# A change to a kernel

A Trainium2 kernel in raw Bass. Each change is traced through the code before it is run; then its result is given, and at the end why.

## The inputs

From the reference program:

~~~python
kernel_name = 'mk_early_fusion_d1_tok_img1024_r4_230333'
~~~

The reference program's inputs, by name, type and shape:

~~~text
x: float32 [64, 3, 96, 96]
txt: float32 [64, 32, 256]
L0_tok_W_lin: float32 [256, 768]
L0_tok_b_lin: float32 [256]
L0_tok_class_token: float32 [1, 1, 256]
L0_tok_position_embeddings: float32 [1, 37, 256]
L0_attn_W_dq: float32 [256, 64]
L0_attn_W_uq: float32 [64, 256]
L0_attn_q_ln_g: float32 [64]
L0_attn_q_ln_b: float32 [64]
L0_attn_W_dkv: float32 [256, 64]
L0_attn_W_ukv: float32 [64, 512]
L0_attn_kv_ln_g: float32 [64]
L0_attn_kv_ln_b: float32 [64]
L0_attn_W_o: float32 [256, 256]
L0_ffn_w12: float32 [8, 1024, 256]
L0_ffn_w3: float32 [8, 256, 512]
L0_ffn_gate_w: float32 [8, 256]
~~~

## The kernel

This version passes the check below. Parts that the changes do not touch are left out, as marked.

~~~python
import concourse.bass as bass
from concourse import mybir
from contextlib import ExitStack
P = 128
BATCH, IMG, TXT = 64, 36, 32
S = 1 + IMG + TXT
TOKENS = BATCH * S
HEAD_ROWS = 5
BODY = 32
SPLIT = P // HEAD_ROWS
BODY_TILES = BATCH * BODY // P
HEAD_TILES = -(-BATCH // SPLIT)
TOKEN_TILES = 2 * BODY_TILES + HEAD_TILES
PADDED = TOKEN_TILES * P
D = 256
F = 768
FK = F // P
DK = D // P
EMBEDDED = BODY_TILES + HEAD_TILES
HEADS, DH = 16, 16
PAIR = 2 * S
PAIRS = HEADS // 2
ROWS = 8
SLOTS = -(-S // ROWS)
KEYS = [3 * ROWS, 6 * ROWS, S]
# ... lines 26 to 31 stand in the diff
E = 8
# ... lines 33 to 38 stand in the diff
ROW = D + E
EPS = 1e-5
UNROLL = 8
MASKED = -1e30
def build(nc, patches, txt, w_lin, pos_tiled, offset_tiled, w_down, gamma, beta, w_uq, w_uk, w_uv, w_o, w_o_rows, w12, w3, out):
    fp32 = mybir.dt.float32
    i32 = mybir.dt.int32
    ALU = mybir.AluOpType
    ACT = mybir.ActivationFunctionType
    AX = mybir.AxisListType
    normed_rows = nc.dram_tensor("normed_rows", [PADDED, D], fp32, kind="Internal").ap()
    prob_rows = nc.dram_tensor("prob_rows", [PADDED, E], fp32, kind="Internal").ap()
    ctx = ExitStack()
    with ctx:
        def sem(name):
            return ctx.enter_context(nc.semaphore(name))
        def sb(stack, name, shape, dt=fp32):
            return stack.enter_context(nc.sbuf_tensor(name, shape, dt))
        def ps(stack, name, shape, dt=fp32):
            return stack.enter_context(nc.psum_tensor(name, shape, dt))
        W3 = sb(ctx, "W3", [P, E * HK * D])
        W12 = [sb(ctx, "W12_0", [P, E * 2 * HID])]
        scores_all = sb(ctx, "scores_all", [P, TOKEN_TILES, E])
        ident = sb(ctx, "ident", [P, P])
        consts_ready = sem("consts_ready")
        pads_cleared = sem("pads_cleared")
        before = sb(ctx, "before", [P, P])
# ... lines 66 to 73 left out
        store = sb(ctx, "store", [P, 4 * ROW + 3 * D])
# ... lines 75 to 78 left out
        until_gate(nc, sb, ps, sem, locals())
        route_and_experts(nc, ctx, sb, ps, sem, locals())
def until_gate(nc, sb, ps, sem, env):
    with ExitStack() as ctx:
        absorbed = sb(ctx, "absorbed", [P, PAIRS // 2, P])
        w_v = sb(ctx, "w_v", [P, P])
        w_o_sb = sb(ctx, "w_o_sb", [P, DK, ROW])
        minus_half = sb(ctx, "minus_half", [P, 2])
        zero_rows = sb(ctx, "zero_rows", [P, D])
        c_t = sb(ctx, "c_t", [P, TOKENS + ROWS])
        rows = sb(ctx, "rows", [P, TOKEN_TILES, ROW])
        c_swap = sb(ctx, "c_swap", [P, 4, SPAN])
# ... lines 91 to 97 stand in the diff
        output(nc, sb, ps, sem, env)
def after(eng, semaphore, value):
    if not (isinstance(value, int) and value <= 0):
        eng.wait_ge(semaphore, value)
def run_steps(eng, body, head, end, total, cycle=2):
    def peeled(n, count):
        body(n, n % cycle, lambda k: 0 <= n - k < count)
# ... lines 105 to 107 left out
    with eng.Fori(0, (end - head) // UNROLL) as i:
        for j in range(UNROLL):
            body(i * UNROLL + (head + j), (head + j) % cycle, lambda k: True)
# ... lines 111 to 117 left out
def tokens_of(t):
    if t < BODY_TILES:
        return t * (P // BODY), P // BODY, HEAD_ROWS, BODY
    if t < 2 * BODY_TILES:
        return (t - BODY_TILES) * (P // BODY), P // BODY, 1 + IMG, TXT
    b = (t - 2 * BODY_TILES) * SPLIT
    return b, min(SPLIT, BATCH - b), 0, HEAD_ROWS
# ... lines 125 to 127 left out
def load_swapped(sp, env, c):
    c_swap, c_t, keys_in = env["c_swap"], env["c_t"], env["keys_in"]
    for k in range(2):
        sp.dma_start(c_swap[k * PROJ:(k + 1) * PROJ, c % 4, :],
                     c_t[(1 - k) * PROJ:(2 - k) * PROJ, c * CHUNK * S:c * CHUNK * S + SPAN]).then_inc(keys_in[c % 4], 16)
# ... lines 133 to 140 stand in the diff
    for i, t in enumerate(WITH_PATCH):
        if i < BODY_TILES:
            ORDER.append(BODY_TILES + i)
        ORDER.append(t)
    PATCH_NO = {t: i for i, t in enumerate(WITH_PATCH)}
    N = len(ORDER)
    LOADS = 8
    PARTS = [1, 3, 4, 4, 4]
    PART_OF = [q for q, many in enumerate(PARTS) for _ in range(many)]
    with ExitStack() as ctx:
        patch_sb = [env["W12"][0][:, n * FK * P:(n + 1) * FK * P].rearrange("p (k t) -> p k t", k=FK) for n in range(LOADS)]
# ... lines 152 to 154 left out
        at = (FK + 4) * D
# ... lines 156 to 211 left out
        def _(sp):
            sp.dma_start(w_lin_sb[:, :, :], env["w_lin"].rearrange("(k p) d -> p k d", p=P)).then_inc(w_lin_in, 16)
            for m in range(EMBEDDED):
                if m >= LOADS:
                    sp.wait_ge(emb_mm, m - LOADS + 1)
                sp.dma_start(patch_sb[m % LOADS][:, :, :].rearrange("p k t -> p (k t)"),
                             patches[:, m * FK * P:(m + 1) * FK * P]).then_inc(patch_in[m % LOADS], 16)
                if m == 0:
                    sp.dma_start(base_sb[:, :, :], env["pos_tiled"].rearrange("(f p) d -> p f d", p=P)).then_inc(base_in, 16)
                    sp.dma_start(offset_sb[:, :, :], env["offset_tiled"].rearrange("(f p) d -> p f d", p=P)).then_inc(base_in, 16)
# ... lines 222 to 227 left out
            sp.dma_start(w_o_sb[:, :, 0:D], env["w_o"].rearrange("(k p) d -> p k d", p=P)).then_inc(later_in, 16)
            needed = [HEADS_AT, *range(5), *range(BODY_TILES, BODY_TILES + 5)]
            sp.wait_ge(c_t_cleared, 1)
            sp.wait_ge(ct_copied, max(ORDER.index(t) for t in needed) + 1)
            for c in range(4):
                load_swapped(sp, env, c)
            sp.wait_ge(later_in, 16 * 3)
        @block.gpsimd
        def _(pool):
            pool.memset(ident[:, :], 0.0).then_inc(consts_ready, 1)
            pool.memset(minus_half[:, :], -0.5).then_inc(consts_ready, 1)
            pool.memset(center[:, 1, :], -1.0 / D).then_inc(consts_ready, 1)
            pool.wait_ge(consts_ready, 3)
            pool.affine_select(out=ident[:, :], in_=ident[:, :], compare_op=ALU.not_equal, fill=1.0, base=0,
                               pattern=[[-1, P]], channel_multiplier=1).then_inc(consts_ready, 1)
            pool.memset(zero_rows[:, :], 0.0).then_inc(consts_ready, 1)
# ... lines 244 to 252 stand in the diff
                if active(2):
                    n = s - 2
                    pool.wait_ge(spread_z_done, n + 1)
                    after(pool, cn_ready, n - 1)
                    pool.tensor_tensor(rstd[n % 2][:, :], spread_z[n % 2][:, :], minus_half[:, :],
                                       ALU.pow).then_inc(rstd_done, 1)
                    pool.tensor_copy(rows[:, ORDER[n], D:ROW], z_sb[n % 3][:, P:WIDE]).then_inc(logits_kept, 1)
            steps(body)
        @block.scalar
        def _(act):
# ... lines 263 to 273 left out
            def body(s, active):
                if s == 3:
                    act.wait_ge(absorbed_done, 1)
                    act.activation(absorbed[:, :, :].rearrange("p h d -> p (h d)"), ps_absorbed[:, :],
                                   ACT.Copy).then_inc(absorbed_copied, 1)
                    act.wait_ge(gated_done, 1)
                    act.activation(w_o_sb[:, :, D:ROW], ps_gated, ACT.Copy).then_inc(gated_copied, 1)
                    act.wait_ge(affine_in, 32)
                if active(0):
                    act.wait_ge(xt_done, s + 1)
                    after(act, z_done, s - 1)
                    act.activation(x_t[s % 2][:, :, :], ps_xt[s % 2], ACT.Copy).then_inc(xt_copied, 1)
                if active(5):
                    n = s - 5
                    b, many, first, length = tokens_of(ORDER[n])
                    act.wait_ge(ct_done, n + 1)
                    by_batch = c_t[:, 0:TOKENS].rearrange("p (b s) -> p b s", s=S)
                    act.activation(by_batch[:, b:b + many, first:first + length],
                                   ps_ct[n % 2][:, 0:many * length].rearrange("p (b s) -> p b s", b=many),
                                   ACT.Identity, bias=beta_sb[:, 0:1], scale=gamma_sb[:, 0:1]).then_inc(ct_copied, 1)
                if active(1):
                    n = s - 1
                    act.wait_ge(z_copied, n + 1)
                    after(act, spread_z_done, n - 1)
                    for g in range(2):
                        act.activation(squares[n % 2][:, g, :], z_sb[n % 3][:, g * PROJ:(g + 1) * PROJ], ACT.Square,
                                       accum_out=sum_sq[n % 2][:, g:g + 1]).then_inc(squared, 1)
# ... lines 301 to 356 left out
        def _(pe):
# ... lines 358 to 365 left out
            def body(s, active):
# ... lines 367 to 372 left out
                if active(1):
# ... lines 374 to 378 left out
                    for k in range(DK):
                        mm = pe.matmul(ps_z[n % 2], x_t[n % 2][:, k, :], w_c[:, k, :], start=(k == 0), stop=(k == DK - 1))
                    mm.then_inc(z_done, 1)
                if active(5):
# ... lines 383 to 389 left out
                    pe.transpose(ps_ct[n % 2], cn[n % 3][:, :, :].rearrange("p g c -> p (g c)"),
                                 ident[:, :]).then_inc(ct_done, 1)
                if s == 2:
                    pe.wait_ge(heads_in, 32)
                    for h in range(HEADS):
                        pair, o = h // 2, h % 2
                        part = slice(pair // 2 % 2 * PROJ, (pair // 2 % 2 + 1) * PROJ)
                        at = (pair // 4 * 2 + pair % 2) * P + o * PROJ
                        mm = pe.matmul(ps_absorbed[part, at:at + PROJ], wq_heads[:, h, :], wk_heads[:, h, :],
                                       start=True, stop=True)
                    mm.then_inc(absorbed_done, 1)
                    pe.wait_ge(w_o_in, 16)
                    for k in range(DK):
                        for j in range(DK):
                            mm = pe.matmul(ps_gated[:, k, :], w_o_rows_sb[:, j, k * P:(k + 1) * P], w_c[:, j, P:WIDE],
                                           start=(j == 0), stop=(j == DK - 1))
                    mm.then_inc(gated_done, 1)
                if with_patch(s + 2):
# ... lines 408 to 411 left out
                    after(pe, emb_added, m - 1)
                    for k in range(FK):
                        mm = pe.matmul(ps_emb[m % 2], patch_sb[m % LOADS][:, k, :], w_lin_sb[:, k, :],
                                       start=(k == 0), stop=(k == FK - 1))
                    mm.then_inc(emb_mm, 1)
# ... lines 417 to 442 stand in the diff
        zero_marked, masked_done, max_done, shifted, exp_done = (
            sem("zero_marked"), sem("masked_done"), sem("max_done"), sem("shifted"), sem("exp_done"))
# ... lines 445 to 621 stand in the diff
            dve.tensor_scalar(lane_i[:, 1:2], lane_i[:, 0:1], 3, None, ALU.arith_shift_right).then_inc(lanes_made, 1)
            dve.tensor_copy(lane[:, 0:1], lane_i[:, 0:1]).then_inc(lanes_made, 1)
            dve.wait_ge(lanes_made, 2)
            dve.tensor_copy(lane[:, 1:2], lane_i[:, 1:2]).then_inc(lanes_made, 1)
            dve.wait_ge(lanes_made, 3)
            dve.scalar_tensor_tensor(lane[:, 2:3], lane[:, 1:2], -float(ROWS), lane[:, 0:1], ALU.mult,
                                     ALU.add).then_inc(lanes_made, 1)
# ... lines 629 to 668 stand in the diff
    out, rows, scores_all, minus_half, w_o_sb, o_t = (
        env[n] for n in ("out", "rows", "scores_all", "minus_half", "w_o_sb", "o_t"))
    with ExitStack() as ctx:
        iota_i = sb(ctx, "iota_i", [P, 2 * P + E + TILES + TOKEN_TILES], env["i32"])
        h_out, xn2, h_stored, xn2_stored = (env[n] for n in ("h_out", "xn2", "h_stored", "xn2_stored"))
# ... lines 674 to 678 left out
        ps_wo = [ps(ctx, f"ps_wo{n}", [P, 512])[:, 0:ROW] for n in range(4)]
# ... lines 680 to 689 left out
        def _(sp):
            for t in range(N):
                sp.wait_ge(h_out_ready, t + 1)
                sp.dma_start(out[t * P:(t + 1) * P, :], h_out[t % 4][:, 0:D]).then_inc(h_stored[t % 4], 16)
                if t >= 2:
                    sp.wait_ge(xn2_ready, t - 1)
                    sp.dma_start(normed_rows[(t - 2) * P:(t - 1) * P, :], xn2[(t - 2) % 3][:, :]).then_inc(xn2_stored[(t - 2) % 3], 16)
            for t in range(N - 2, N):
                sp.wait_ge(xn2_ready, t + 1)
                sp.dma_start(normed_rows[t * P:(t + 1) * P, :], xn2[t % 3][:, :]).then_inc(xn2_stored[t % 3], 16)
        @block.gpsimd
        def _(pool):
# ... lines 702 to 705 left out
            at = 0
# ... lines 707 to 727 left out
            def body(s, active):
                if active(3):
                    t = s - 3
                    act.wait_ge(shift2_done, t + 1)
                    after(act, xn2_stored[t % 3], 16 * (t // 3))
                    act.activation(scores_all[:, t, :], h_out[t % 4][:, D:ROW], ACT.Copy,
                                   scale=rstd2[t % 3][:, 0:1]).then_inc(gate_copied, 1)
                    act.activation(xn2[t % 3][:, :], h_out[t % 4][:, 0:D], ACT.Identity, bias=shift2[t % 2][:, 0:1],
                                   scale=rstd2[t % 3][:, 0:1]).then_inc(xn2_ready, 1)
# ... lines 737 to 747 left out
            def body(s, active):
                if active(0):
                    dve.wait_ge(wo_done, s + 1)
                    after(dve, h_stored[s % 4], 16 * (s // 4))
                    after(dve, xn2_ready, s - 3)
                    n = real_rows(s)
                    dve.tensor_tensor(h_out[s % 4][0:n, :], ps_wo[s % 4][0:n, :], rows[0:n, s, :],
                                      ALU.add).then_inc(h_out_ready, 1)
                if active(1):
                    t = s - 1
                    dve.wait_ge(stats2_done, t + 1)
                    after(dve, shift2_done, t - 2)
                    dve.bn_aggr(mv2[t % 3][:, :], stats2[t % 2][:, :]).then_inc(mv2_done, 1)
                if active(2):
                    t = s - 2
                    dve.wait_ge(rstd2_done, t + 1)
                    after(dve, xn2_ready, t - 1)
                    dve.scalar_tensor_tensor(shift2[t % 2][:, :], mv2[t % 3][:, 0:1], -1.0, rstd2[t % 3][:, :], ALU.mult,
                                             ALU.mult).then_inc(shift2_done, 1)
                if active(0):
                    dve.wait_ge(h_out_ready, s + 1)
                    dve.bn_stats(stats2[s % 2][:, :], h_out[s % 4][:, 0:D]).then_inc(stats2_done, 1)
                if active(1):
                    t = s - 1
                    dve.wait_ge(mv2_done, t + 1)
                    after(dve, rstd2_done, t - 1)
                    dve.tensor_scalar(spread2[t % 2][:, :], mv2[t % 3][:, 1:2], EPS, None, ALU.add).then_inc(spread2_done, 1)
            steps(body)
def route_and_experts(nc, outer, sb, ps, sem, env):
    fp32, i32, ALU, ACT, AX = env["fp32"], env["i32"], env["ALU"], env["ACT"], env["AX"]
    out, normed_rows, prob_rows, scores_all, ident = (
        env[n] for n in ("out", "normed_rows", "prob_rows", "scores_all", "ident"))
    tie_rank, before, real, ones, tile_no, token_f, place, trash_row, made = (
        env[n] for n in ("tie_rank", "before", "real", "ones", "tile_no", "token_f", "place", "trash_row", "made"))
    NT = TOKEN_TILES
    BUNCH = 7
    ctx = ExitStack()
    with ctx:
        W12 = [*env["W12"], sb(ctx, "W12_1", [P, E * 2 * HID])]
# ... lines 787 to 792 left out
        both = sb(ctx, "both", [P, NT, E])
# ... lines 794 to 838 left out
        weights_in = sem("weights_in")
# ... lines 840 to 856 left out
        HEAD, END, ALL = 8, TILES - 4, TILES + 2
        BUNCHES = [(t, n) for t in range(0, NT, BUNCH) for n in range(TOP)]
        def spread(table, g, width):
            t, n = BUNCHES[g]
            return table[:, n, t:t + BUNCH].unsqueeze(2).to_broadcast([P, BUNCH, width])
        def expert_of(eng, t):
            at = tile_expert_i[0:1, t:t + 1] if isinstance(t, int) else tile_expert_i[0:1, bass.ds(t, 1)]
            return eng.value_load(at, min_val=0, max_val=E - 1)
# ... lines 865 to 870 stand in the diff
        @block.gpsimd
        def _(pool):
            last_row = pool.to_reg(OUT_ROWS - 1)
            last_token = pool.to_reg(PADDED - 1)
            def gather(par, index):
# ... lines 876 to 887 left out
            def body(s, par, active):
                if active(-AHEAD):
                    known = s + AHEAD + 1 if isinstance(s, int) else pool.to_reg(s + AHEAD + 1)
                    turned = s + 1 if isinstance(s, int) else pool.to_reg(s + 1)
                    pool.wait_ge(slots_ready, 1)
                    pool.wait_ge(source_known, known)
                    pool.wait_ge(xt_done, turned)
# ... lines 895 to 922 left out
        def _(dve):
# ... lines 924 to 1010 left out
            def body(s, par, active):
# ... lines 1012 to 1018 left out
                if active(1):
# ... lines 1020 to 1023 left out
                    dve.tensor_tensor(hidden_t[1 - par][:, :, :].rearrange("p c t -> p (c t)"), gated[:, :],
                                      ps_h[1 - par][:, 1, :], ALU.mult).then_inc(hidden_ready, 1)
                if active(2):
                    t = s - 2
                    after(dve, y_added, 16 * (t - 1) if isinstance(t, int) else (t - 1) * 16)
# ... lines 1029 to 1033 left out
                    dve.wait_ge(weight_known, t + 1)
                    after(dve, y_added, 16 * (t - 1) if isinstance(t, int) else (t - 1) * 16)
                    dve.tensor_scalar(y_sb[par][:, :], ps_y[par][:, 0:D], weight[par][:, 0:1], None,
                                      ALU.mult).then_inc(y_ready, 1)
            peeled = run_steps(dve, body, HEAD, END, TILES)
            for s in range(END, ALL):
# ... lines 1040 to 1049 stand in the diff
                act.wait_ge(tile_marked, g + 1)
                after(act, bunch_added, g - 1)
                for i in range(BUNCH):
                    act.activation(at_tile[g % 2][:, i, :], in_tile[g % 2][:, i, :], ACT.Copy,
                                   scale=token_f[:, t + i:t + i + 1]).then_inc(token_marked, 1)
            act.activation(warm[0:1, 0:1], ones[0:1, 0:1], ACT.Silu)
            def body(s, par, active):
                def copy_turned():
                    act.wait_ge(xt_done, s + 1)
                    after(act, h_done, s - 1)
                    act.activation(x_t[par][:, :, :], ps_xt[:, :, :], ACT.Copy).then_inc(xt_copied, 1)
                def stage_weights():
                    expert = expert_of(act, s)
                    after(act, h_done, s - 1)
                    for k in range(DK):
                        last = act.activation(w_tile[par][:, k, :], W12[k][:, bass.ds(expert * (2 * HID), 2 * HID)], ACT.Copy)
                    last.then_inc(w_staged, 1)
                if active(0):
                    if isinstance(s, int) and s == 0:
                        stage_weights()
                        copy_turned()
                    else:
                        copy_turned()
                        stage_weights()
                if active(1):
                    act.wait_ge(gate_done, s)
# ... lines 1076 to 1082 stand in the diff
        @block.tensor
        def _(pe):
            pe.wait_ge(both_ready, 1)
            pe.wait_ge(made, 15)
            choice = both[:, :, :].rearrange("p b e -> p (b e)")
            pe.matmul(ps_prefix, before[:, :], choice, start=True, stop=True)
            pe.matmul(ps_total, ones[:, :], choice, start=True, stop=True).then_inc(prefix_done, 1)
            for g, (t, n) in enumerate(BUNCHES):
                pe.wait_ge(row_marked, g + 1)
                for i in range(BUNCH):
                    used = real_rows(t + i)
                    pe.wait_ge(token_marked, g * BUNCH + i + 1)
                    mm = pe.matmul(ps_owner, at_row[g % 2][0:used, i, :], at_tile[g % 2][0:used, i, :],
                                   start=(g == 0 and i == 0), stop=(g == len(BUNCHES) - 1 and i == BUNCH - 1))
                mm.then_inc(bunch_added, 1)
            pe.wait_ge(slots_ready, 1)
            pe.wait_ge(tile_expert_ready, 1)
            def body(s, par, active):
                if active(2):
                    down_expert = expert_of(pe, s - 2)
                if active(0):
                    pe.wait_ge(x_loaded[par], 16 * (s // 2 + 1) if isinstance(s, int) else (s - par + 2) * 8)
                    after(pe, xt_copied, s)
                    for k in range(DK):
                        mm = pe.transpose(ps_xt[:, k, :], x_in[par][:, k * P:(k + 1) * P], ident[:, :])
                    mm.then_inc(xt_done, 1)
                if active(1):
# ... lines 1110 to 1113 left out
                    for half in range(2):
                        for c in range(HK):
                            for k in range(DK):
                                mm = pe.matmul(ps_h[1 - par][:, half, c * P:(c + 1) * P],
# ... lines 1118 to 1147 left out
    half = BODY_TILES // 2
# ... lines 1149 to 1184 left out
    body, text = y[0:per].reshape(BATCH, BODY, D), y[per:2 * per].reshape(BATCH, TXT, D)
    head = y[2 * per:PADDED].reshape(HEAD_TILES, P, D)[:, 0:SPLIT * HEAD_ROWS].reshape(HEAD_TILES * SPLIT, HEAD_ROWS, D)
    return np.concatenate([head[0:BATCH], body, text], axis=1)
~~~

## The check

Each version is built for the chip and then run in the instruction-level simulator with its race detector on. The run must end, and the outputs must be finite and agree with the reference within bounds. A version can fail by a data race, a semaphore race, a deadlock, NaN or inf, wrong values, a read of memory that it has not written, or a refusal by the build. The simulator fills memory that was never written with NaN and refuses most reads of bytes that still belong to an earlier tile.

## Change 1, to the kernel above

~~~diff
--- before.py
+++ after.py
@@ -26,6 +26,7 @@
 OFFSETS = [3 * sum(KEYS[:k]) for k in range(3)]
 WIDTH = 3 * sum(KEYS)
 REACH = S + SLOTS * ROWS
+TURNED = 2 * SLOTS * P
 CHUNK = 4
 SPAN = CHUNK * S + REACH - PAIR
 PROJ = D // 4
@@ -33,6 +34,7 @@
 TOP = 2
 HID = 512
 HK = HID // P
+EARLY = 3
 TILES = (TOKENS * TOP - E) // P + E
 OUT_ROWS = PADDED + P
 WIDE = P + E
@@ -91,7 +93,6 @@
         keys_in = [sem(f"keys_in{n}") for n in range(4)]
         o_t = sb(ctx, "o_t", [P, DK, PADDED])
         v_sb = [sb(ctx, f"v_sb{n}", [S, HEADS // 2, 4, DH]) for n in range(4)]
-        p_t = [sb(ctx, f"p_t{n}", [S, SLOTS * P]) for n in range(2)]
         env = {**env, **locals()}
         front(nc, sb, ps, sem, env)
         attention(nc, sb, ps, sem, env)
@@ -133,8 +134,8 @@
 def front(nc, sb, ps, sem, env):
     ALU, ACT, AX = env["ALU"], env["ACT"], env["AX"]
     patches, txt, ident, rows, c_t = (env[n] for n in ("patches", "txt", "ident", "rows", "c_t"))
-    absorbed, w_v, w_o_sb, minus_half, o_t, v_sb, p_t, zero_rows, consts_ready = (
-        env[n] for n in ("absorbed", "w_v", "w_o_sb", "minus_half", "o_t", "v_sb", "p_t", "zero_rows", "consts_ready"))
+    absorbed, w_v, w_o_sb, minus_half, o_t, v_sb, zero_rows, consts_ready = (
+        env[n] for n in ("absorbed", "w_v", "w_o_sb", "minus_half", "o_t", "v_sb", "zero_rows", "consts_ready"))
     HEADS_AT = 2 * BODY_TILES
     WITH_PATCH = [HEADS_AT, *range(BODY_TILES // 2), HEADS_AT + 1, *range(BODY_TILES // 2, BODY_TILES), HEADS_AT + 2]
     ORDER = []
@@ -244,9 +245,7 @@
             pool.memset(c_t[:, TOKENS:TOKENS + ROWS], 0.0).then_inc(c_t_cleared, 1)
             for n in range(4):
                 pool.memset(v_sb[n][:, :, :, :], 0.0).then_inc(consts_ready, 1)
-            for n in range(2):
-                pool.memset(p_t[n][:, :], 0.0).then_inc(consts_ready, 1)
-            pool.wait_ge(consts_ready, 11)
+            pool.wait_ge(consts_ready, 9)
             pool.wait_ge(base_in, 32)
             pool.tensor_tensor(base_sb[:, :, :], base_sb[:, :, :], offset_sb[:, :, :], ALU.add).then_inc(base_ready, 1)
             def body(s, active):
@@ -417,26 +416,29 @@
             steps(body)
 def attention(nc, sb, ps, sem, env):
     ALU, ACT, AX = env["ALU"], env["ACT"], env["AX"]
-    absorbed, w_v, c_t, c_swap, keys_in, o_t, v_sb, p_t, ident = (
-        env[n] for n in ("absorbed", "w_v", "c_t", "c_swap", "keys_in", "o_t", "v_sb", "p_t", "ident"))
+    absorbed, w_v, c_t, c_swap, keys_in, o_t, v_sb, ident = (
+        env[n] for n in ("absorbed", "w_v", "c_t", "c_swap", "keys_in", "o_t", "v_sb", "ident"))
+    GROUPS = [(o, k) for o in range(2) for k in range(3)]
     with ExitStack() as ctx:
         g_sb = [sb(ctx, f"g_sb{n}", [P, 2, SLOTS, PAIRS, ROWS]) for n in range(2)]
         blocked = sb(ctx, "blocked", [P, WIDTH])
-        key_rank = sb(ctx, "key_rank", [P, WIDTH], env["i32"])
+        masked = sb(ctx, "masked", [P, 2, WIDTH])
         lane_i = sb(ctx, "lane_i", [P, 2], env["i32"])
         lane = sb(ctx, "lane", [P, 3])
-        masked = sb(ctx, "masked", [P, WIDTH])
-        probs = [*(env["store"][:, n * WIDTH:(n + 1) * WIDTH] for n in range(3)), sb(ctx, "probs3", [P, WIDTH])]
-        row_max = sb(ctx, "row_max", [P, SLOTS])
-        row_sum = sb(ctx, "row_sum", [P, SLOTS])
-        inv_sum = [sb(ctx, f"inv_sum{n}", [P, SLOTS]) for n in range(2)]
-        ps_s = [ps(ctx, f"ps_s{n}", [P, 512]) for n in range(2)]
-        ps_g = [ps(ctx, f"ps_g{n}", [P, 512])[:, 0:2 * REACH].rearrange("p (h t) -> p h t", h=2) for n in range(2)]
-        ps_pt = [ps(ctx, f"ps_pt{n}", [P, 512]) for n in range(2)]
-        ps_vo = ps(ctx, "ps_vo", [P, 2, 512])
-        ps_v = ps_vo[0:S, :, 0:P]
-        ps_o = ps_vo[:, 1, D:D + DK * SLOTS * ROWS].rearrange("p (u q) -> p u q", u=DK)
+        key_rank = sb(ctx, "key_rank", [P, WIDTH], env["i32"])
+        probs = [*(env["store"][:, n * 2 * WIDTH:(n + 1) * 2 * WIDTH].rearrange("p (o c) -> p o c", o=2) for n in range(2)),
+                 sb(ctx, "probs2", [P, 2, WIDTH])[:, :, :]]
+        p_t = [env["W12"][0][0:S, E * 2 * HID - (n + 1) * TURNED:E * 2 * HID - n * TURNED] for n in range(2)]
+        row_max = sb(ctx, "row_max", [P, 2, SLOTS])
+        row_sum = sb(ctx, "row_sum", [P, 2, SLOTS])
+        inv_sum = [sb(ctx, f"inv_sum{n}", [P, 2, SLOTS]) for n in range(2)]
+        ps_s = [ps(ctx, f"ps_s{n}", [P, 2, 512]) for n in range(2)]
+        ps_gv = ps(ctx, "ps_gv", [P, 2, 512])
+        ps_g = [ps_gv[:, k, 0:2 * REACH].rearrange("p (h t) -> p h t", h=2) for k in range(2)]
+        ps_v = ps_gv[0:S, :, 0:2 * P].rearrange("p k (i c) -> p i k c", i=2)
+        ring = [ps(ctx, f"ring{n}", [P, 512]) for n in range(2)]
         ranks_made, lanes_made, blocked_made = sem("ranks_made"), sem("lanes_made"), sem("blocked_made")
+        pt_cleared = sem("pt_cleared")
         g_done, g_copied = sem("g_done"), sem("g_copied")
         v_done, v_copied = sem("v_done"), sem("v_copied")
         scores_done = sem("scores_done")
@@ -445,177 +447,209 @@
         sum_done, inv_done, probs_ready = sem("sum_done"), sem("inv_done"), sem("probs_ready")
         pt_done, pt_copied = sem("pt_done"), sem("pt_copied")
         o_done, o_copied = sem("o_done"), sem("o_copied")
-        ALL = BATCH + 6
+        NP = BATCH // 2
         block = ctx.enter_context(nc.Block())
-        def run(eng, body):
-            for s in range(ALL):
-                body(s, s % 4, lambda k: 0 <= s - k < BATCH)
+        def run(body):
+            for s in range(NP + 4):
+                body(s, lambda k: 0 <= s - k < NP)
         def by_slot(tile, k):
-            return tile[:, OFFSETS[k]:OFFSETS[k] + 3 * KEYS[k]].rearrange("p (j c) -> p j c", j=3)
+            return tile[:, :, OFFSETS[k]:OFFSETS[k] + 3 * KEYS[k]].rearrange("p o (j c) -> p o j c", j=3)
+        def over_keys(tile, k):
+            return tile[:, :, 3 * k:3 * k + 3].unsqueeze(3).to_broadcast([P, 2, 3, KEYS[k]])
+        def turned_bank(s, r):
+            return ring[(7 * s + (r + 1 if r else 0)) % 2]
+        def sums_bank(s):
+            return ring[(7 * s + 1) % 2][:, 0:4 * SLOTS * ROWS].rearrange("p (i u q) -> p i u q", i=2, u=DK)
         @block.sync
         def _(sp):
             out, zero_rows, pads_cleared = (env[n] for n in ("out", "zero_rows", "pads_cleared"))
             W3, early_in = env["W3"], sem("early_in")
             for c in range(3, BATCH // CHUNK):
                 if c >= 4:
-                    sp.wait_ge(scores_done, (c - 3) * CHUNK)
+                    sp.wait_ge(v_done, (c - 3) * CHUNK // 2)
                     load_swapped(sp, env, c)
                 if c < 3 + E:
                     e = c - 3
                     sp.dma_start(W3[:, e * HK * D:(e + 1) * HK * D].rearrange("p (c d) -> p c d", c=HK),
                                  env["w3"][e].rearrange("(c p) d -> p c d", p=P)).then_inc(early_in, 16)
-                    sp.dma_start(env["W12"][0][:, e * 2 * HID:(e + 1) * 2 * HID],
-                                 env["w12"][e, 0:P, :]).then_inc(early_in, 16)
-            sp.wait_ge(early_in, 16 * E * 2)
+                    if e < EARLY:
+                        sp.dma_start(env["W12"][0][:, e * 2 * HID:(e + 1) * 2 * HID],
+                                     env["w12"][e, 0:P, :]).then_inc(early_in, 16)
+            sp.wait_ge(early_in, 16 * (E + EARLY))
             sp.dma_start(out[PADDED:OUT_ROWS, :], zero_rows[:, :]).then_inc(pads_cleared, 16)
             sp.wait_ge(pads_cleared, 16)
         @block.gpsimd
         def _(pool):
             pool.iota(lane_i[:, 0:1], pattern=[[0, 1]], base=0, channel_multiplier=1).then_inc(ranks_made, 1)
             for k in range(3):
-                pool.iota(by_slot(key_rank, k), pattern=[[-ROWS, 3], [1, KEYS[k]]], base=-3 * ROWS * k,
+                pool.iota(key_rank[:, OFFSETS[k]:OFFSETS[k] + 3 * KEYS[k]].rearrange("p (j c) -> p j c", j=3),
+                          pattern=[[-ROWS, 3], [1, KEYS[k]]], base=-3 * ROWS * k,
                           channel_multiplier=0).then_inc(ranks_made, 1)
-            def body(s, quarter, active):
-                par = quarter % 2
-                if active(3):
-                    b = s - 3
-                    inverted = b + 1 if isinstance(b, int) else pool.to_reg(b + 1)
-                    pool.wait_ge(inv_done, inverted)
-                    x = probs[(quarter - 3) % 4]
+            for n in range(2):
+                pool.memset(p_t[n], 0.0).then_inc(pt_cleared, 1)
+            pool.wait_ge(pt_cleared, 2)
+            def body(s, active):
+                if active(2):
+                    m = s - 2
+                    pool.wait_ge(inv_done, m + 1)
                     for k in range(3):
-                        last = pool.tensor_tensor(
-                            by_slot(x, k), by_slot(x, k),
-                            inv_sum[1 - par][:, 3 * k:3 * k + 3].unsqueeze(2).to_broadcast([P, 3, KEYS[k]]), ALU.mult)
+                        last = pool.tensor_tensor(by_slot(probs[m % 3], k), by_slot(probs[m % 3], k),
+                                                  over_keys(inv_sum[m % 2], k), ALU.mult)
                     last.then_inc(probs_ready, 1)
-            run(pool, body)
+            run(body)
         @block.scalar
         def _(act):
-            def body(s, quarter, active):
-                par = quarter % 2
-                def copy_projected(k):
-                    act.wait_ge(g_done, s + 1)
-                    if k == 0 and par == 0:
-                        after(act, scores_done, s - 2)
-                    h = 4 * par + 2 * k
-                    for a in range(2):
+            def body(s, active):
+                def copy_projected(half):
+                    act.wait_ge(g_done, 2 * s + half + 1)
+                    if half == 0:
+                        after(act, scores_done, s - 1)
+                    for k in range(2):
+                        h = 4 * half + 2 * k
+                        for a in range(2):
+                            last = act.activation(
+                                g_sb[s % 2][:, a, :, h:h + 2, :].rearrange("p j h q -> p h j q"),
+                                ps_g[k][:, :, a * S:a * S + SLOTS * ROWS].rearrange("p h (j q) -> p h j q", q=ROWS),
+                                ACT.Copy)
+                    last.then_inc(g_copied, 1)
+                def copy_turned(r):
+                    m, (o, k) = s - 3, GROUPS[r]
+                    act.wait_ge(pt_done, 6 * m + r + 1)
+                    if r == 0:
+                        after(act, o_done, m - 1)
+                        if m == 0:
+                            act.wait_ge(pt_cleared, 2)
+                    at = (o * SLOTS + 3 * k) * P
+                    act.activation(p_t[m % 2][0:KEYS[k], at:at + 3 * P], turned_bank(s, r)[0:KEYS[k], 0:3 * P],
+                                   ACT.Copy).then_inc(pt_copied, 1)
+                if active(0):
+                    copy_projected(0)
+                if active(2):
+                    m = s - 2
+                    act.wait_ge(shifted, m + 1)
+                    act.activation(probs[m % 3], probs[m % 3], ACT.Exp, scale=float(DH) ** -0.5).then_inc(exp_done, 1)
+                if active(3):
+                    copy_turned(0)
+                if active(0):
+                    copy_projected(1)
+                if active(4):
+                    m = s - 4
+                    act.wait_ge(o_done, m + 1)
+                    sums = sums_bank(s)
+                    places = [(2 * BODY_TILES + b // SPLIT) * P + b % SPLIT * HEAD_ROWS for b in (2 * m, 2 * m + 1)]
+                    if places[1] == places[0] + HEAD_ROWS:
+                        act.activation(
+                            o_t[:, :, places[0]:places[0] + 2 * HEAD_ROWS].rearrange("p u (i r) -> p i u r", i=2),
+                            sums[:, :, :, 0:HEAD_ROWS], ACT.Copy)
+                    else:
+                        for i in range(2):
+                            act.activation(o_t[:, :, places[i]:places[i] + HEAD_ROWS], sums[:, i, :, 0:HEAD_ROWS], ACT.Copy)
+                    by_kind = o_t[:, :, 0:2 * BODY_TILES * P].rearrange("p u (g b r) -> p u g b r", g=2, r=BODY)
+                    for i in range(2):
+                        last = act.activation(by_kind[:, :, :, 2 * m + i, :],
+                                              sums[:, i, :, HEAD_ROWS:S].rearrange("p u (g r) -> p u g r", g=2), ACT.Copy)
+                    last.then_inc(o_copied, 1)
+                if active(3):
+                    m = s - 3
+                    copy_turned(1)
+                    act.wait_ge(v_done, m + 1)
+                    after(act, o_done, m - 1)
+                    for i in range(2):
                         last = act.activation(
-                            g_sb[quarter // 2][:, a, :, h:h + 2, :].rearrange("p j h q -> p h j q"),
-                            ps_g[k][:, :, a * S:a * S + SLOTS * ROWS].rearrange("p h (j q) -> p h j q", q=ROWS), ACT.Copy)
-                    last.then_inc(g_copied, 1)
-                def copy_turned(k):
-                    b = s - 5
-                    act.wait_ge(pt_done, 3 * b + k + 1)
-                    if k == 0:
-                        after(act, o_done, b - 1)
-                    act.activation(p_t[b % 2][0:KEYS[k], 3 * k * P:(3 * k + 3) * P],
-                                   ps_pt[(b + k) % 2][0:KEYS[k], 0:3 * P], ACT.Copy).then_inc(pt_copied, 1)
-                if active(5):
-                    copy_turned(0)
-                    copy_turned(1)
-                if active(0):
-                    copy_projected(0)
-                    copy_projected(1)
-                if active(2):
-                    b = s - 2
-                    act.wait_ge(v_done, b + 1)
-                    after(act, o_done, b - 3)
-                    act.activation(v_sb[b % 4][:, :, 0:4:3, :].rearrange("p (k g) i d -> p k g i d", k=2),
-                                   ps_v.rearrange("p k (g i d) -> p k g i d", i=2, d=DH), ACT.Copy).then_inc(v_copied, 1)
-                if active(5):
-                    copy_turned(2)
-                if active(3):
-                    b = s - 3
-                    act.wait_ge(shifted, b + 1)
-                    x = probs[b % 4]
-                    act.activation(x[:, :], x[:, :], ACT.Exp, scale=float(DH) ** -0.5).then_inc(exp_done, 1)
-                if active(5):
-                    b = s - 5
-                    act.wait_ge(o_done, b + 1)
-                    at = (2 * BODY_TILES + b // SPLIT) * P + b % SPLIT * HEAD_ROWS
-                    act.activation(o_t[:, :, at:at + HEAD_ROWS], ps_o[:, :, 0:HEAD_ROWS], ACT.Copy)
-                    by_kind = o_t[:, :, 0:2 * BODY_TILES * P].rearrange("p u (g b r) -> p u g b r", g=2, r=BODY)
-                    act.activation(by_kind[:, :, :, b, :], ps_o[:, :, HEAD_ROWS:S].rearrange("p u (g r) -> p u g r", g=2),
-                                   ACT.Copy).then_inc(o_copied, 1)
-            run(act, body)
+                            v_sb[2 * (m % 2) + i][:, :, 0:4:3, :].rearrange("p (k g) i d -> p k g i d", k=2),
+                            ps_v[:, i, :, :].rearrange("p k (g i d) -> p k g i d", i=2, d=DH), ACT.Copy)
+                    last.then_inc(v_copied, 1)
+                    for r in range(2, 6):
+                        copy_turned(r)
+            run(body)
         @block.tensor
         def _(pe):
-            def body(s, quarter, active):
-                par = quarter % 2
+            def keys_of(b, o, width):
+                if o:
+                    return c_t[PROJ:P, b * S:b * S + width]
+                at = b % CHUNK * S
+                return c_swap[0:PROJ, b // CHUNK % 4, at:at + width]
+            def body(s, active):
+                def project(half):
+                    b = 2 * s
+                    if half == 0:
+                        if b % CHUNK == 0:
+                            pe.wait_ge(keys_in[b // CHUNK % 4], 32 * (b // (4 * CHUNK) + 1))
+                        after(pe, v_copied, s - 3)
+                    after(pe, g_copied, 2 * s + half)
+                    at = b % CHUNK * S
+                    for h in range(2):
+                        pe.matmul(ps_g[0][:, h, :], absorbed[0:PROJ, 2 * half + h, :], c_t[0:PROJ, b * S:b * S + REACH],
+                                  start=True, stop=True)
+                        mm = pe.matmul(ps_g[1][:, h, :], absorbed[PROJ:P, 2 * half + h, :],
+                                       c_swap[PROJ:P, b // CHUNK % 4, at:at + REACH], start=True, stop=True)
+                    mm.then_inc(g_done, 1)
                 def scores():
-                    b, buf = s - 2, (quarter - 2) % 4 // 2
-                    pe.wait_ge(g_copied, s * 2 - 2 if b % 2 else s * 2)
-                    after(pe, masked_done, b - 1)
+                    m = s - 1
+                    pe.wait_ge(g_copied, 2 * m + 2)
+                    after(pe, masked_done, m - 1)
                     for j in range(SLOTS):
                         k = j // 3
                         col = OFFSETS[k] + (j % 3) * KEYS[k]
-                        for o in range(2):
+                        for i, o in ((0, 0), (1, 1), (1, 0), (0, 1)):
                             half = slice(o * PROJ, (o + 1) * PROJ)
-                            mm = pe.matmul(ps_s[par][half, col:col + KEYS[k]],
-                                           g_sb[buf][half, par, j, :, :].rearrange("p h q -> p (h q)"),
-                                           keys_of(b, o, KEYS[k]), start=True, stop=True)
+                            mm = pe.matmul(ps_s[m % 2][i * PROJ:(i + 1) * PROJ, o, col:col + KEYS[k]],
+                                           g_sb[m % 2][half, i, j, :, :].rearrange("p h q -> p (h q)"),
+                                           keys_of(2 * m + i, o, KEYS[k]), start=True, stop=True)
                     mm.then_inc(scores_done, 1)
-                def keys_of(b, o, width):
-                    if o:
-                        return c_t[PROJ:P, b * S:b * S + width]
-                    at = b % CHUNK * S
-                    return c_swap[0:PROJ, b // CHUNK % 4, at:at + width]
-                def project():
-                    if s % CHUNK == 0:
-                        pe.wait_ge(keys_in[s // CHUNK % 4], 32 * (s // (4 * CHUNK) + 1))
-                    pair = s - par
-                    at = pair % CHUNK * S
-                    after(pe, g_copied, 2 * s)
-                    for h in range(2):
-                        pe.matmul(ps_g[0][:, h, :], absorbed[0:PROJ, 2 * par + h, :], c_t[0:PROJ, pair * S:pair * S + REACH],
-                                  start=True, stop=True)
-                        mm = pe.matmul(ps_g[1][:, h, :], absorbed[PROJ:P, 2 * par + h, :],
-                                       c_swap[PROJ:P, pair // CHUNK % 4, at:at + REACH], start=True, stop=True)
-                    mm.then_inc(g_done, 1)
-                def values():
-                    b = s - 2
-                    after(pe, v_copied, b)
-                    after(pe, o_copied, b - 3)
-                    for k in range(2):
-                        mm = pe.matmul(ps_v[:, k, :], keys_of(b, k, S), w_v[k * PROJ:(k + 1) * PROJ, :], start=True, stop=True)
-                    mm.then_inc(v_done, 1)
-                def turn(k):
-                    b = s - 5
-                    if k == 0:
-                        pe.wait_ge(probs_ready, b + 1)
-                    after(pe, pt_copied, 3 * b + k - 1)
+                def turn(r):
+                    m, (o, k) = s - 3, GROUPS[r]
+                    if r == 0:
+                        pe.wait_ge(probs_ready, m + 1)
+                        after(pe, pt_copied, 6 * m - 1)
+                    elif r == 2:
+                        after(pe, o_copied, m)
+                    else:
+                        pe.wait_ge(pt_copied, 6 * m + max(r - 1, 1))
                     for j in range(3):
                         at = OFFSETS[k] + j * KEYS[k]
-                        mm = pe.transpose(ps_pt[(b + k) % 2][0:KEYS[k], j * P:(j + 1) * P],
-                                          probs[b % 4][:, at:at + KEYS[k]], ident[:, :])
+                        mm = pe.transpose(turned_bank(s, r)[0:KEYS[k], j * P:(j + 1) * P],
+                                          probs[m % 3][:, o, at:at + KEYS[k]], ident[:, :])
                     mm.then_inc(pt_done, 1)
+                def values():
+                    m = s - 3
+                    pe.wait_ge(g_copied, min(2 * s + 2, 2 * NP))
+                    after(pe, v_copied, m)
+                    for i in range(2):
+                        for k in range(2):
+                            mm = pe.matmul(ps_v[:, i, k, :], keys_of(2 * m + i, k, S), w_v[k * PROJ:(k + 1) * PROJ, :],
+                                           start=True, stop=True)
+                    mm.then_inc(v_done, 1)
                 def times_v():
-                    b = s - 5
-                    pe.wait_ge(v_copied, min(b + 4, BATCH))
-                    pe.wait_ge(pt_copied, 3 * b + 3)
-                    after(pe, o_copied, b)
-                    turned = p_t[b % 2][:, :].rearrange("k (j c q) -> k j c q", j=SLOTS, q=ROWS)
-                    for u in range(DK):
-                        for i in range(2):
-                            for g in range(4):
-                                mm = pe.matmul(ps_o[32 * g:32 * g + 32, u, :],
-                                               v_sb[b % 4][:, 4 * u + g, 2 * i:2 * i + 2, :],
-                                               turned[:, :, PAIRS * i + 4 * u + g, :],
-                                               start=(i == 0), stop=(i == 1))
+                    m = s - 4
+                    pe.wait_ge(v_copied, m + 1)
+                    pe.wait_ge(pt_copied, 6 * m + 6)
+                    turned = p_t[m % 2].rearrange("k (o j i c q) -> k o j i c q", o=2, j=SLOTS, i=2, q=ROWS)
+                    for i in range(2):
+                        for u in range(DK):
+                            for o in range(2):
+                                for g in range(4):
+                                    mm = pe.matmul(sums_bank(s)[32 * g:32 * g + 32, i, u, :],
+                                                   v_sb[2 * (m % 2) + i][:, 4 * u + g, 2 * o:2 * o + 2, :],
+                                                   turned[:, o, :, i, 4 * u + g, :],
+                                                   start=(o == 0), stop=(o == 1))
                     mm.then_inc(o_done, 1)
-                if active(5):
+                if active(0):
+                    project(0)
+                if active(1):
+                    scores()
+                if active(3):
                     turn(0)
+                if active(0):
+                    project(1)
+                if active(4):
+                    times_v()
+                if active(3):
                     turn(1)
-                if active(0):
-                    project()
-                if active(2):
                     values()
-                if active(5):
-                    turn(2)
-                if active(2):
-                    scores()
-                if active(5):
-                    times_v()
-            run(pe, body)
+                    for r in range(2, 6):
+                        turn(r)
+            run(body)
         @block.vector
         def _(dve):
             dve.wait_ge(ranks_made, 4)
@@ -629,40 +663,38 @@
             dve.wait_ge(lanes_made, 4)
             dve.tensor_scalar(blocked[:, :], key_rank[:, :], lane[:, 2:3], None, ALU.is_gt).then_inc(blocked_made, 1)
             dve.wait_ge(blocked_made, 1)
-            def body(s, quarter, active):
-                par = quarter % 2
+            blocked_twice = blocked[:, :].unsqueeze(1).to_broadcast([P, 2, WIDTH])
+            def body(s, active):
+                if active(1):
+                    m, x = s - 1, probs[(s - 1) % 3]
+                    dve.wait_ge(scores_done, m + 1)
+                    dve.scalar_tensor_tensor(masked[:, :, :], ps_s[m % 2][:, :, 0:WIDTH], 0.0, blocked_twice, ALU.is_equal,
+                                             ALU.max).then_inc(zero_marked, 1)
                 if active(2):
-                    b, x = s - 2, probs[(quarter - 2) % 4]
-                    dve.wait_ge(scores_done, b + 1)
-                    dve.scalar_tensor_tensor(masked[:, :], ps_s[par][:, 0:WIDTH], 0.0, blocked[:, :], ALU.is_equal,
-                                             ALU.max).then_inc(zero_marked, 1)
-                if active(3):
-                    b3, x3 = s - 3, probs[(quarter - 3) % 4]
-                    dve.wait_ge(exp_done, b3 + 1)
+                    e, y = s - 2, probs[(s - 2) % 3]
+                    dve.wait_ge(exp_done, e + 1)
                     for k in range(3):
-                        last = dve.tensor_reduce(row_sum[:, 3 * k:3 * k + 3], by_slot(x3, k), AX.X, ALU.add)
+                        last = dve.tensor_reduce(row_sum[:, :, 3 * k:3 * k + 3], by_slot(y, k), AX.X, ALU.add)
                     last.then_inc(sum_done, 1)
+                if active(1):
+                    dve.wait_ge(zero_marked, m + 1)
+                    after(dve, pt_done, (m - 2) * 6)
+                    dve.scalar_tensor_tensor(x, masked[:, :, :], MASKED, ps_s[m % 2][:, :, 0:WIDTH], ALU.mult,
+                                             ALU.add).then_inc(masked_done, 1)
                 if active(2):
-                    dve.wait_ge(zero_marked, b + 1)
-                    after(dve, pt_done, (b - 3) * 3)
-                    dve.scalar_tensor_tensor(x[:, :], masked[:, :], MASKED, ps_s[par][:, 0:WIDTH], ALU.mult,
-                                             ALU.add).then_inc(masked_done, 1)
-                if active(3):
-                    dve.wait_ge(sum_done, b3 + 1)
-                    after(dve, probs_ready, s - 4)
-                    dve.reciprocal(inv_sum[1 - par][:, :], row_sum[:, :]).then_inc(inv_done, 1)
-                if active(2):
-                    dve.wait_ge(masked_done, b + 1)
+                    dve.wait_ge(sum_done, e + 1)
+                    after(dve, probs_ready, e - 1)
+                    dve.reciprocal(inv_sum[e % 2][:, :, :], row_sum[:, :, :]).then_inc(inv_done, 1)
+                if active(1):
+                    dve.wait_ge(masked_done, m + 1)
                     for k in range(3):
-                        last = dve.tensor_reduce(row_max[:, 3 * k:3 * k + 3], by_slot(x, k), AX.X, ALU.max)
+                        last = dve.tensor_reduce(row_max[:, :, 3 * k:3 * k + 3], by_slot(x, k), AX.X, ALU.max)
                     last.then_inc(max_done, 1)
-                    dve.wait_ge(max_done, b + 1)
+                    dve.wait_ge(max_done, m + 1)
                     for k in range(3):
-                        last = dve.tensor_tensor(by_slot(x, k), by_slot(x, k),
-                                                 row_max[:, 3 * k:3 * k + 3].unsqueeze(2).to_broadcast([P, 3, KEYS[k]]),
-                                                 ALU.subtract)
+                        last = dve.tensor_tensor(by_slot(x, k), by_slot(x, k), over_keys(row_max, k), ALU.subtract)
                     last.then_inc(shifted, 1)
-            run(dve, body)
+            run(body)
 def output(nc, sb, ps, sem, env):
     ALU, ACT = env["ALU"], env["ACT"]
     normed_rows = env["normed_rows"]
@@ -865,6 +897,11 @@
         block = ctx.enter_context(nc.Block())
         @block.sync
         def _(sp):
+            for e in range(E):
+                for k in range(DK):
+                    if k or e >= EARLY:
+                        sp.dma_start(W12[k][:, e * 2 * HID:(e + 1) * 2 * HID],
+                                     env["w12"][e, k * P:(k + 1) * P, :]).then_inc(weights_in, 16)
             sp.wait_ge(probs_known, 1)
             sp.dma_start(prob_rows.rearrange("(p t) e -> p t e", p=P), dense[0][:, :, :]).then_inc(probs_stored, 16)
             sp.wait_ge(probs_stored, 16)
@@ -1040,10 +1077,6 @@
                 peeled(s, TILES)
         @block.scalar
         def _(act):
-            for k in range(1, DK):
-                for e in range(E):
-                    act.dma_start(W12[k][:, e * 2 * HID:(e + 1) * 2 * HID],
-                                  env["w12"][e, k * P:(k + 1) * P, :]).then_inc(weights_in, 16)
             act.wait_ge(gap_ready, 1)
             act.activation(small[:, :], small[:, :], ACT.Exp).then_inc(gap_exp, 1)
             for g, (t, n) in enumerate(BUNCHES):
@@ -1076,7 +1109,7 @@
                     after(act, hidden_ready, s - 1)
                     act.activation(gated[:, :], ps_h[1 - par][:, 0, :], ACT.Silu).then_inc(silu_done, 1)
             act.wait_ge(tile_expert_ready, 1)
-            act.wait_ge(weights_in, 16 * E)
+            act.wait_ge(weights_in, 16 * (2 * E - EARLY))
             peeled = run_steps(act, body, HEAD, END, TILES)
             for s in range(END, ALL):
                 peeled(s, TILES)
~~~

### Trace

1. Hunks in order.
 - Constants: `TURNED = 2 * SLOTS * P` = 2304 and `EARLY = 3` are new.
 - `p_t` leaves `until_gate`; `front` drops its name, two memsets and two counts of `consts_ready` (11 to 9).
 - `attention` goes from one batch to a pair per step: new `masked`, `probs` (3 buffers), `p_t` inside W12_0, row statistics, `ps_s` (2x2 banks), `ps_gv`, `ring`, `pt_cleared`.
 - All five engine streams are rewritten.
 - The expert phase moves weight loads from ACT to SP; the `weights_in` target becomes `16 * (2 * E - EARLY)`.

2. Numbers: S=69, SLOTS=9, KEYS=[24,48,69], WIDTH=423, REACH=141, NP=32. PSUM: `ps_s` takes 4 banks, `ps_gv` 2 and `ring` 2, which is 8 of 8. SBUF loses 2*1152*4 = 9216 B per partition; it gains 1692 (`masked`), 1692 (`probs2`) and 144 B, so the phase shrinks. The two `probs` in `store` need 4*423 = 1692 of 4*264+768 = 1824 columns.

3. Is `consts_ready` 9 reachable? The printed increments are ident, minus_half, center, affine_select, zero_rows and four `v_sb`: nine. Waits in left-out lines are not visible.

4. Where does `p_t` lie? W12_0 has 8192 columns: p_t[0] is 5888..8191 and p_t[1] is 3584..5887. Early loads with `e < EARLY` reach column 3071, so they are disjoint. `patch_sb` held columns 0..6143 in the preceding block, so stale patches lie under part of `p_t`. Rows 24..68 of the k=0 groups are read by `times_v` but never copied; they need zeros. `pool.memset(p_t[n], 0.0)` covers 69 rows, ACT waits `pt_cleared` 2 before its first `copy_turned(0)`, and PE follows through `pt_copied`. Later copies never touch the rows from KEYS[k] on, and each slot keeps its k, so the zeros stay.

5. Shared `ps_gv`: can projection and values overwrite each other? At step s, `project(0)` waits `v_copied` s-3 and `g_copied` 2s. The values of step s-1 are pair s-4, whose copy makes the count s-3: exact. `project(1)` waits 2s+1. `values` waits 2s+2 (64 at the tail), so both halves have been copied out. s=3: project(0) needs 6, project(1) 7, values 8. Closed.

6. Row tiles into one bank collide by the Trainium skill's PSUM rules. In `scores`, contraction half o goes to bank o, and i only selects output partitions 0 or 64. In `project`, half 0 goes to `ps_g[0]` and half 1 to `ps_g[1]`. In `values`, half k goes to bank k. Each row tile has its own bank.

7. The ring: positions are 7s for r=0, 7s+1 for sums, and 7s+2..7s+6 for r=1..5; next step begins at 7s+7. Banks alternate, so each writer must wait for the position two back.
 - r=0: r=4 of the previous pair, count 6m-1; the code has `6 * m - 1`.
 - Sums: r=5 of pair s-4+1-1, that is pair s-4, count 6(s-4)+6; `pt_copied, 6 * m + 6` with m=s-4.
 - r=1: needs r=0 copied, 6m+1; `max(r - 1, 1)` gives 1.
 - r=2: needs the sums of pair m-1, `o_copied` m.
 - r=3,4,5: need 6m+2, +3, +4; the code gives r-1.
 At m=0, r=2 has no earlier tenant. Middle trip s=10: m=7, turn(0) waits 41, times_v (m=6) waits 42, turn(1) waits 43, turn(2) waits o_copied 7. All match.

8. Does that form a cycle? PE per step: project0, scores, turn0, project1, times_v, turn1, values, turn2-5. ACT: copy0, exp(s-2), T0, copy1, sums, T1, v copy, T2-5. The matching items come in the same order. exp(s-2) needs `shifted` from DVE step s-1, which needs scores of PE step s-1. DVE step s needs scores of PE step s, exp of ACT step s and `pt_done` (s-3)*6 from PE step s-1. turn(0) needs `probs_ready` s-2, Pool's step s-1. Every edge goes to an earlier step or earlier in the same one. Last trip s=35: only pair 31's `times_v`, waiting 192 = 6*32.

9. Buffer reuse. `g_sb[s%2]`: `scores_done` s-1 covers pair s-2. `ps_s[m%2]`: `masked_done` m-1 covers pair m-2, after both DVE reads. `probs[m%3]`: `pt_done` (m-2)*6 covers pair m-3. `inv_sum[e%2]`: `probs_ready` e-1. `p_t` and `v_sb`: `o_done` m-1 covers pair m-2. All exact.

10. `c_swap`: loading chunk c evicts chunk c-4, whose last pair is 2c-7; `(c - 3) * CHUNK // 2` = 2c-6 is its count. Scores and projection of that pair precede its values on PE, and the skill states matmuls complete in program order. Chunk 4: v_done 2, at PE step 4; needed at step 8. `at + REACH` peaks at 138+141 = 279 = SPAN. For c_t, 62*69+141 = 4419, within 4424.

11. Are the values right? Score rows are now i*64 + h*8 + q with head parity o in the free dimension. `lane[:, 2:3]` is partition mod 8, still q. Transposed columns split as `(o j i c q)`, c = 2304/(2*9*2*8) = 8, and times_v picks o, i, 4u+g with `2 * o:2 * o + 2` of `v_sb`: parity 0 fills the first 16 outputs, parity 1 the last. Accumulation runs o=0 then o=1 per quadrant g; interleaving is only across quadrants, and the next (i,u) starts after the former ends. No open group is cleared.

12. Output copies: `places` differ by 5 except pair (24,25), at 120 and 128 within the head tiles; the else branch takes it. `by_kind` takes 2m+i with 64 columns from `HEAD_ROWS:S`. Sums use 288 of 512 columns, all partitions written.

13. Operand legality: `by_slot` and `over_keys` give [P,2,3,K], three free dimensions, matching the 3-D two-tensor layout. `scalar_tensor_tensor` has one PSUM input spanning two banks; the skill allows one instruction to read several banks. Pool touches only SBUF. In-place exp takes a two-dimensional view.

14. Weights: `early_in` gets 8 + 3 = 11 completions and waits 16*11. In the expert block, k=0 sends e=3..7 (5) and k=1 sends 8: 13 = 2*8-3, and ACT waits 16*13 before staging. SP's later waits are on other engines that do not need the weights first. The old `p_t` columns are overwritten two blocks after their last reader.

15. Every traced reuse has an exact wait. The riskiest new access is PE reusing the two ring banks between transposes and sums; `after(pe, o_copied, m)` and `6 * m + max(r - 1, 1)` close it. Residual risk lies in the left-out lines and builder checks on the deeper patterns. A pass is expected.

Verdict before the run: it passes the check (chance of passing: 87 in 100).

### Result

The version passed the check. It also gave the right result on a Trainium2 chip.

## Why change 1 passed

A near version failed with a data race:

~~~text
PsumBankConflict: PSUM bank conflict (core 0): PE WRITE(ring1) and the earlier Activation READ(ring1) both use PSUM bank 7, partitions 0-31, and nothing orders them: the earlier instruction is Activation instruction #188 and engine PE is only synchronized with Activation instructions through #187.
Prior Instruction I-2090 : ACT Activation wait:S[pt_done]>=2 out=[dt.float32@W12_0_set+6272:[[8192, 48], [1, 384]]] in=[dt.float32@ring1_set:[[512, 48], [1, 384]], 0, 1, 0] func=ActivationFunctionType.Copy  update:S[pt_copied]++1
[cut]
~~~

From that version to this one:

~~~diff
--- before.py
+++ after.py
@@ -606,5 +606,5 @@
                         after(pe, o_copied, m)
                     else:
-                        pe.wait_ge(pt_copied, 6 * m + max(r - 2, 0) + (1 if r == 1 else 0))
+                        pe.wait_ge(pt_copied, 6 * m + max(r - 1, 1))
                     for j in range(3):
                         at = OFFSETS[k] + j * KEYS[k]
~~~

The riskiest place is PE writing a ring bank again before ACT has copied it out. `turned_bank` alternates two banks and `sums_bank` takes a place in the same sequence, so the position two back must be read first. Position 7s+4 (r=3) follows 7s+2 (r=1), whose copy is the second of the pair: `pt_copied` must reach 6m+2. The line `pe.wait_ge(pt_copied, 6 * m + max(r - 1, 1))` asks for exactly that.

In the near version r=3 waits for 6m+1, which only the r=0 copy supplies. The message names the ACT instruction: `pt_done` at 2 and destination column 6272 = 5888 + 384 with 48 rows, so pair 0, r=1, read from `ring1`. The PE write is not identified, but is likely the r=3 transpose, since at s=3 position 25 is odd. PE's newest ACT ordering, #187, is likely the last activation of `copy_projected(1)`, immediately before the r=1 copy and covered by the `g_copied` wait in `values`.

The rule, a bank and quadrant may not be used by two engines unordered, comes from the message and agrees with the Trainium skill's PSUM rules. This version also gave the right result on the chip.

The trace in hindsight. The forecast was right. Step 7 decided it: its positions and required counts recompute, including 6m+2, 6m+3 and 6m+4 for r=3, 4 and 5, and step 15 names the very wait that the near version weakens. One clause of step 14 is inexact: SP's later waits in the expert block are `probs_known` and `probs_stored`, and the second counts SP's own DMA, not another engine; its conclusion stands. Step 3 left `consts_ready` waits in unprinted lines open, and step 14's view of SP's later waits in the expert block rests partly on left-out lines; step 15 left builder checks on the deeper patterns open. The pass settles these for the simulator, and the chip run gave the right result.

To carry over. When transposes and sums of several kinds share a small ring of PSUM banks, list the positions in issue order and check that each writer's wait counts the copy of the bank's previous tenant, not the copy before it.
